# Last-round tail of the PNN kernel: row moves on the sync queue issued per chunk, PSUM banks of the final half-batch pieces reassigned, and the dense matmul moved earlier in the tensor order

A Trainium2 kernel in raw Bass, reviewed for correctness before it was run.

## The reference

~~~python
import numpy as np
import jax
import jax.numpy as jnp
def _softmax(x, axis=-1):
    return jax.nn.softmax(x, axis=axis)
def _gelu(x):
    return jax.nn.gelu(x, approximate=True)
def _silu(x):
    return jax.nn.silu(x)
def _sigmoid(x):
    return jax.nn.sigmoid(x)
def _layernorm(x, axis=-1, eps=1e-05):
    m = jnp.mean(x, axis=axis, keepdims=True)
    v = jnp.var(x, axis=axis, keepdims=True)
    return (x - m) / jnp.sqrt(v + eps)
def _scatter_add(tgt, idx, src, axis=0):
    return tgt.at[idx].add(src)
def _segment_sum(src, seg, n):
    return jax.ops.segment_sum(src, seg, n)
kernel_name = 'mk_rec_standalone_d1_rec_r8_b08e5a'
def setup_inputs(seed: int=0):
    np.random.seed(seed)
    _w = jnp.asarray
    def _rec_inputs():
        import jax
        import jax.numpy as jnp
        _rk = jax.random.key(seed)
        r_dense_inputs = -0.00338568 + 1.0005 * jax.random.normal(jax.random.fold_in(_rk, 1), (2048, 13), jnp.float32)
        r_sparse_inputs = jnp.stack([jax.random.randint(jax.random.fold_in(jax.random.fold_in(_rk, 2), 0), (2048,), 2, 12500, jnp.int32), jax.random.randint(jax.random.fold_in(jax.random.fold_in(_rk, 2), 1), (2048,), 1, 99999, jnp.int32), jax.random.randint(jax.random.fold_in(jax.random.fold_in(_rk, 2), 2), (2048,), 0, 12500, jnp.int32), jax.random.randint(jax.random.fold_in(jax.random.fold_in(_rk, 2), 3), (2048,), 5, 12500, jnp.int32), jax.random.randint(jax.random.fold_in(jax.random.fold_in(_rk, 2), 4), (2048,), 20, 99993, jnp.int32), jax.random.randint(jax.random.fold_in(jax.random.fold_in(_rk, 2), 5), (2048,), 0, 99993, jnp.int32), jax.random.randint(jax.random.fold_in(jax.random.fold_in(_rk, 2), 6), (2048,), 2, 99999, jnp.int32), jax.random.randint(jax.random.fold_in(jax.random.fold_in(_rk, 2), 7), (2048,), 2, 99995, jnp.int32), jax.random.randint(jax.random.fold_in(jax.random.fold_in(_rk, 2), 8), (2048,), 0, 99999, jnp.int32), jax.random.randint(jax.random.fold_in(jax.random.fold_in(_rk, 2), 9), (2048,), 2, 99986, jnp.int32), jax.random.randint(jax.random.fold_in(jax.random.fold_in(_rk, 2), 10), (2048,), 4, 99999, jnp.int32), jax.random.randint(jax.random.fold_in(jax.random.fold_in(_rk, 2), 11), (2048,), 15, 99999, jnp.int32), jax.random.randint(jax.random.fold_in(jax.random.fold_in(_rk, 2), 12), (2048,), 0, 99989, jnp.int32), jax.random.randint(jax.random.fold_in(jax.random.fold_in(_rk, 2), 13), (2048,), 5, 99990, jnp.int32), jax.random.randint(jax.random.fold_in(jax.random.fold_in(_rk, 2), 14), (2048,), 2, 99996, jnp.int32), jax.random.randint(jax.random.fold_in(jax.random.fold_in(_rk, 2), 15), (2048,), 3, 99994, jnp.int32), jax.random.randint(jax.random.fold_in(jax.random.fold_in(_rk, 2), 16), (2048,), 0, 99998, jnp.int32), jax.random.randint(jax.random.fold_in(jax.random.fold_in(_rk, 2), 17), (2048,), 13, 99998, jnp.int32), jax.random.randint(jax.random.fold_in(jax.random.fold_in(_rk, 2), 18), (2048,), 10, 12498, jnp.int32), jax.random.randint(jax.random.fold_in(jax.random.fold_in(_rk, 2), 19), (2048,), 0, 99999, jnp.int32), jax.random.randint(jax.random.fold_in(jax.random.fold_in(_rk, 2), 20), (2048,), 0, 99995, jnp.int32), jax.random.randint(jax.random.fold_in(jax.random.fold_in(_rk, 2), 21), (2048,), 1, 99998, jnp.int32), jax.random.randint(jax.random.fold_in(jax.random.fold_in(_rk, 2), 22), (2048,), 1, 99997, jnp.int32), jax.random.randint(jax.random.fold_in(jax.random.fold_in(_rk, 2), 23), (2048,), 2, 99989, jnp.int32), jax.random.randint(jax.random.fold_in(jax.random.fold_in(_rk, 2), 24), (2048,), 6, 12500, jnp.int32), jax.random.randint(jax.random.fold_in(jax.random.fold_in(_rk, 2), 25), (2048,), 2, 99995, jnp.int32)], axis=1)
        return (r_dense_inputs, r_sparse_inputs)
    r_dense_inputs, r_sparse_inputs = _rec_inputs()
    def _L0_rec_setup():
        import jax, jax.numpy as jnp
        import numpy as np
        FIELD_NUM = 26
        N_DENSE = 13
        EMBED_DIM = 32
        VOCAB = 12500
        HIDDEN = [256, 128, 64]
        BATCH = 2048
        key = jax.random.key(seed)
        ks = jax.random.split(key, 10)
        u = lambda k, shape, s=0.05: jax.random.uniform(k, shape, jnp.float32, -s, s)
        dense_inputs = jax.random.normal(ks[0], (BATCH, N_DENSE), jnp.float32)
        sparse_inputs = jax.random.randint(ks[1], (BATCH, FIELD_NUM), 0, VOCAB, jnp.int64)
        tables = u(ks[2], (FIELD_NUM, VOCAB, EMBED_DIM))
        w_z = u(ks[3], (FIELD_NUM, EMBED_DIM, HIDDEN[0]))
        w_p = u(ks[4], (FIELD_NUM, FIELD_NUM, HIDDEN[0]))
        l_b = u(ks[5], (HIDDEN[0],))
        W1 = u(ks[6], (HIDDEN[0] + N_DENSE, HIDDEN[1]))
        b1 = jnp.zeros((HIDDEN[1],), jnp.float32)
        Wf = u(ks[7], (HIDDEN[1], 1))
        bf = jnp.zeros((1,), jnp.float32)
        return dict(dense_inputs=dense_inputs, sparse_inputs=sparse_inputs, tables=tables, w_z=w_z, w_p=w_p, l_b=l_b, W1=W1, b1=b1, Wf=Wf, bf=bf)
    _L0_rec_all = _L0_rec_setup()
    _L0_rec_in = {k: v for k, v in _L0_rec_all.items() if k in ('tables', 'w_z', 'w_p', 'l_b', 'W1', 'b1', 'Wf', 'bf')}
    del _L0_rec_all
    return {'r_dense_inputs': r_dense_inputs, 'r_sparse_inputs': r_sparse_inputs, 'L0_rec_tables': _L0_rec_in['tables'], 'L0_rec_w_z': _L0_rec_in['w_z'], 'L0_rec_w_p': _L0_rec_in['w_p'], 'L0_rec_l_b': _L0_rec_in['l_b'], 'L0_rec_W1': _L0_rec_in['W1'], 'L0_rec_b1': _L0_rec_in['b1'], 'L0_rec_Wf': _L0_rec_in['Wf'], 'L0_rec_bf': _L0_rec_in['bf']}
def reference(r_dense_inputs, r_sparse_inputs, L0_rec_tables, L0_rec_w_z, L0_rec_w_p, L0_rec_l_b, L0_rec_W1, L0_rec_b1, L0_rec_Wf, L0_rec_bf):
    import jax
    import jax.numpy as jnp
    def _L0_rec_ref(dense_inputs, sparse_inputs, tables, w_z, w_p, l_b, W1, b1, Wf, bf):
        import jax, jax.numpy as jnp
        import numpy as np
        FIELD_NUM = 26
        N_DENSE = 13
        EMBED_DIM = 32
        VOCAB = 12500
        HIDDEN = [256, 128, 64]
        BATCH = 2048
        embed = tables[jnp.arange(FIELD_NUM)[None, :], sparse_inputs]
        z = embed
        p = jnp.einsum('bfe,bge->bfg', embed, embed)
        l_z = jnp.einsum('bfe,feh->bh', z, w_z)
        l_p = jnp.einsum('bfg,fgh->bh', p, w_p)
        l_1 = jax.nn.relu(jnp.concatenate([l_z + l_p + l_b, dense_inputs], axis=-1))
        h = jax.nn.relu(l_1 @ W1 + b1)
        return jax.nn.sigmoid(h @ Wf + bf)
    y = _L0_rec_ref(r_dense_inputs, r_sparse_inputs, L0_rec_tables, L0_rec_w_z, L0_rec_w_p, L0_rec_l_b, L0_rec_W1, L0_rec_b1, L0_rec_Wf, L0_rec_bf)
    return y
_drawn_inputs = setup_inputs
def setup_inputs(seed=0):
    import zlib
    import numpy as np
    out = dict(_drawn_inputs(seed))
    spreads = {'L0_rec_b1': (0.0, 0.668)}
    factors = {'r_dense_inputs': 7.863,
     'L0_rec_tables': 8.0,
     'L0_rec_w_z': 8.0,
     'L0_rec_w_p': 8.0,
     'L0_rec_l_b': 8.0,
     'L0_rec_W1': 6.393,
     'L0_rec_Wf': 7.371}
    for name, (base, spread) in spreads.items():
        noise = np.random.default_rng([zlib.crc32(name.encode()), seed]).standard_normal(out[name].shape)
        drawn = base * np.exp(spread * noise) if base else spread * noise
        out[name] = jnp.asarray(drawn.astype(out[name].dtype))
    for name, factor in factors.items():
        out[name] = (out[name] * factor).astype(out[name].dtype)
    return out
~~~

## The kernel before

This version passed the check below.

~~~python
from contextlib import ExitStack
import concourse.bass as bass
from concourse import mybir
F32 = mybir.dt.float32
I32 = mybir.dt.int32
U32 = mybir.dt.uint32
ALU = mybir.AluOpType
ACT = mybir.ActivationFunctionType
AX = mybir.AxisListType
P = 128
Q = 32
BANK = 512
DMA = 16
UNITS = [(0, 4), (4, 8), (8, 12), (12, 14), (14, 16)] + [(f, f + 1) for f in range(16, 26)]
STAGES = [(0, 4), (4, 8), (8, 10), (10, 12), (12, 13), (13, 14)] + [(f, f + 1) for f in range(14, 26)]
PAIRS = 351
def pnn_kernel(nc, dense, sparse, tables, w_z, w_low, w_high, l_b, W1, b1, Wf, bf, out):
    BATCH, NF = sparse.shape
    ND = dense.shape[1]
    _, VOCAB, E = tables.shape
    NP, H = w_low.shape
    H1 = W1.shape[1]
    TILES = BATCH // P
    PER = P // E
    CH = (NF + PER - 1) // PER
    LAST = NF - PER * (CH - 1)
    HALVES = H // P
    QUADS = P // Q
    K = BANK // P
    ROUNDS = TILES // K
    FIRST_TILES = K
    NU = len(UNITS)
    NS = len(STAGES)
    MOVED = CH - 1
    BLOCKS = 3
    PLACES = 3
    BLOCK = PLACES * Q
    LATE = LAST * E
    EARLY = NP - (P - LATE)
    TAIL = BLOCKS
    MOVES = [(0, 4), (4, MOVED), (MOVED, CH)]
    NM = len(MOVES)
    SP_MOVE = 1
    PAIR_MOVES = [(0, 2), (2, 3), (TAIL, TAIL + 1)]
    NPM = len(PAIR_MOVES)
    COPIES = 4
    POOL_STAGE = NS - 2
    HALF = K // 2
    PART = BANK // 2
    PRODS = 4
    def pairs_before(g):
        return g * (g + 1) // 2
    def stage_pairs(s):
        first, end = STAGES[s]
        return pairs_before(end) - pairs_before(first)
    def chunk_fields(j):
        return LAST if j == CH - 1 else PER
    def chunk_rows(j):
        return E * chunk_fields(j)
    def unit_of(f):
        return next(u for u, (first, end) in enumerate(UNITS) if first <= f < end)
    def move_of(j):
        return next(m for m, (first, end) in enumerate(MOVES) if first <= j < end)
    def pair_move_of(c):
        return next(m for m, (first, end) in enumerate(PAIR_MOVES) if first <= c < end)
    def block_rows(c):
        return min(EARLY - BLOCK * c, BLOCK) if c < TAIL else P
    def stage_of(f):
        return next(s for s, (first, end) in enumerate(STAGES) if first <= f < end)
    NPAIRS = pairs_before(NF)
    MOST = max(stage_pairs(s) for s in range(NS))
    assert E == Q and PER == QUADS and BATCH % (P * K) == 0 and ND <= Q and H1 == P
    assert NPAIRS == NP == PAIRS and BLOCK * (BLOCKS - 1) < EARLY <= BLOCK * BLOCKS and LATE == 2 * Q
    assert UNITS[-1][1] == STAGES[-1][1] == NF
    table_rows = tables.rearrange("f v e -> (f v) e")
    with ExitStack() as ctx:
        def sb(name, shape, dt=F32):
            return ctx.enter_context(nc.sbuf_tensor(name, shape, dt))
        def ps(name, shape):
            return ctx.enter_context(nc.psum_tensor(name, shape, F32))
        def sem(name):
            return ctx.enter_context(nc.semaphore(name))
        raw = sb("raw", [P, TILES, NF], I32)
        wrap = sb("wrap", [P, TILES, NF])
        bounded = sb("bounded", [P, TILES, NF])
        field_start = sb("field_start", [P, NF], I32)
        which = sb("which", [P, TILES, NF], U32)
        ident = sb("ident", [P, P])
        dense_in = sb("dense_in", [P, TILES, Q])
        dense_T = sb("dense_T", [ND, ROUNDS, QUADS, K, Q])
        wz = sb("wz", [P, MOVED, H])
        w_pair = sb("w_pair", [P, TAIL + 1, H])
        w_back = sb("w_back", [P, TAIL + 1, H])
        w1 = sb("w1", [P, HALVES, H1])
        w1_dense = sb("w1_dense", [ND, H1])
        wf = sb("wf", [H1, 1])
        lb_col = sb("lb_col", [P, HALVES])
        b1_col = sb("b1_col", [H1, 1])
        bf_one = sb("bf_one", [1, 1])
        rows = sb("rows", [P, 2, NF, K, E])
        rows_T = sb("rows_T", [P, CH, PER, K, Q])
        field_rows = sb("field_rows", [P, MOVED, QUADS, K, Q])
        prod = sb("prod", [P, PRODS, K * MOST * E])
        pairs = sb("pairs", [P, K, NP])
        pairs_T = sb("pairs_T", [P, TAIL + 1, K, PLACES, Q])
        pair_rows = sb("pair_rows", [P, TAIL + 1, QUADS, K, Q])
        hidden0 = sb("hidden0", [P, HALVES, BANK])
        hidden1 = sb("hidden1", [H1, BANK])
        scores = sb("scores", [1, BATCH])
        ps_copy = ps("ps_copy", [P, COPIES, PER, K, E])
        ps_h0 = ps("ps_h0", [P, HALVES, BANK])
        ps_h1 = ps("ps_h1", [P, BANK])
        ps_end = ps("ps_end", [P, BANK])
        raw_in = sem("raw_in")
        rest_in = sem("rest_in")
        dense_loaded = sem("dense_loaded")
        wz_in = sem("wz_in")
        w_pair_in = sem("w_pair_in")
        mlp_in = sem("mlp_in")
        start_made = sem("start_made")
        ident_zero = sem("ident_zero")
        ident_made = sem("ident_made")
        wrap_made = sem("wrap_made")
        bounded_made = sem("bounded_made")
        which_made = sem("which_made")
        dense_zeroed = sem("dense_zeroed")
        w_pair_made = sem("w_pair_made")
        dense_turned = sem("dense_turned")
        dense_made = sem("dense_made")
        landed = [[sem(f"landed_{r}_{u}") for u in range(NU)] for r in range(ROUNDS)]
        copied = sem("copied")
        multiplied = sem("multiplied")
        summed = sem("summed")
        pool_multiplied = sem("pool_multiplied")
        rows_moved = sem("rows_moved")
        last_rows_moved = sem("last_rows_moved")
        rows_turned = sem("rows_turned")
        rows_laid = sem("rows_laid")
        pairs_turned = sem("pairs_turned")
        pairs_laid = sem("pairs_laid")
        tail_turned = sem("tail_turned")
        lz_summed = sem("lz_summed")
        lp_summed = sem("lp_summed")
        hidden0_made = sem("hidden0_made")
        half_summed = sem("half_summed")
        half_made = sem("half_made")
        part_made = sem("part_made")
        h1_summed = sem("h1_summed")
        hidden1_made = sem("hidden1_made")
        logit_made = sem("logit_made")
        scored = sem("scored")
        stored = sem("stored")
        MLP_LOADS = 6
        PAIR_END = [BLOCK * PAIR_MOVES[0][1], BLOCK * PAIR_MOVES[1][1], NP]
        FIELD_END = [next(g for g in range(NF) if pairs_before(g + 1) >= end) for end in PAIR_END]
        def ps_copy_bank(c):
            return ps_copy[:, c, :, :, :].rearrange("p f k e -> p (f k e)")
        def products(n, s):
            first, end = STAGES[s]
            return prod[:, n % PRODS, 0:K * stage_pairs(s) * E].rearrange("p (k n e) -> p k n e", k=K, e=E)
        block = ctx.enter_context(nc.Block())
        @block.sync
        def _(sp):
            indices = sparse.rearrange("(p t) f -> p t f", t=TILES)
            sp.dma_start(raw[:, 0:FIRST_TILES, :], indices[:, 0:FIRST_TILES, :]).then_inc(raw_in, DMA)
            sp.dma_start(raw[:, FIRST_TILES:, :], indices[:, FIRST_TILES:, :]).then_inc(rest_in, DMA)
            sp.wait_ge(dense_zeroed, 1)
            sp.dma_start(dense_in[:, :, 0:ND], dense.rearrange("(p t) d -> p t d", t=TILES)).then_inc(dense_loaded, DMA)
            wz_rows = w_z.rearrange("f e h -> (f e) h")
            sp.dma_start(wz[:, :, :], wz_rows[0:MOVED * P, :].rearrange("(j p) h -> p j h", p=P)).then_inc(wz_in, DMA)
            sp.dma_start(w_pair[0:LATE, TAIL, :], wz_rows[MOVED * P:, :]).then_inc(wz_in, DMA)
            for w, w_dram in ((w_pair, w_low), (w_back, w_high)):
                sp.dma_start(w[0:BLOCK, 0:BLOCKS, :], w_dram[0:BLOCK * BLOCKS, :].rearrange("(c p) h -> p c h", p=BLOCK))\
                    .then_inc(w_pair_in, DMA)
                sp.dma_start(w[LATE:P, TAIL, :], w_dram[EARLY:NP, :]).then_inc(w_pair_in, DMA)
            sp.dma_start(w1[:, :, :], W1[0:H, :].rearrange("(c p) n -> p c n", p=P)).then_inc(mlp_in, DMA)
            sp.dma_start(w1_dense[:, :], W1[H:H + ND, :]).then_inc(mlp_in, DMA)
            sp.dma_start(wf[:, :], Wf[:, :]).then_inc(mlp_in, DMA)
            with nc.allow_non_contiguous_dma(reason="bias columns, a few hundred values"):
                sp.dma_start(lb_col[:, :], l_b.rearrange("(c p) -> p c", p=P)).then_inc(mlp_in, DMA)
                sp.dma_start(b1_col[:, :], b1.rearrange("(p o) -> p o", o=1)).then_inc(mlp_in, DMA)
            sp.dma_start(bf_one[:, :], bf.rearrange("(p o) -> p o", o=1)).then_inc(mlp_in, DMA)
            r = ROUNDS - 1
            first, end = MOVES[SP_MOVE]
            sp.wait_ge(rows_turned, CH * r + end)
            sp.wait_ge(lz_summed, MOVED * (r - 1) + end)
            for q in range(QUADS):
                for u in range(PER):
                    sp.dma_start(field_rows[Q * u:Q * (u + 1), first:end, q, :, :].rearrange("p c k b -> p c (k b)"),
                                 rows_T[Q * q:Q * (q + 1), first:end, u, :, :].rearrange("p c k b -> p c (k b)"))\
                        .then_inc(rows_moved, DMA)
            sp.wait_ge(rows_turned, CH * (r + 1))
            sp.wait_ge(lp_summed, (TAIL + 1) * r)
            for q in range(QUADS):
                for u in range(LAST):
                    sp.dma_start(pair_rows[Q * u:Q * (u + 1), TAIL, q, :, :].rearrange("p k b -> p (k b)"),
                                 rows_T[Q * q:Q * (q + 1), MOVED, u, :, :].rearrange("p k b -> p (k b)"))\
                        .then_inc(last_rows_moved, DMA)
            sp.wait_ge(scored, ROUNDS + 1)
            sp.dma_start(out.rearrange("b o -> o b"), scores[:, :]).then_inc(stored, DMA)
            sp.wait_ge(stored, DMA)
        @block.gpsimd
        def _(pool):
            nc.gpsimd.iota(field_start[:, :], pattern=[[VOCAB, NF]], base=0, channel_multiplier=0)\
                .then_inc(start_made, 1)
            nc.gpsimd.memset(ident[:, :], 0.0).then_inc(ident_zero, 1)
            pool.wait_ge(ident_zero, 1)
            nc.gpsimd.affine_select(out=ident[:, :], in_=ident[:, :], compare_op=ALU.not_equal, fill=1.0, base=0,
                                    pattern=[[-1, P]], channel_multiplier=1).then_inc(ident_made, 1)
            for r in range(ROUNDS):
                if r == 0:
                    pool.wait_ge(which_made, 1)
                if r == 1:
                    pool.wait_ge(which_made, 2)
                if r >= 2:
                    pool.wait_ge(multiplied, NS * (r - 1))
                    pool.wait_ge(rows_turned, CH * (r - 1))
                for f in range(NF):
                    for k in range(K):
                        t = K * r + k
                        nc.gpsimd.indirect_dma_start(
                            rows[:, r % 2, f, k, :], None, table_rows,
                            bass.IndirectOffsetOnAxis(ap=which[:, t, f:f + 1], axis=0),
                        ).then_inc(landed[r][unit_of(f)], DMA)
            r = ROUNDS - 1
            for s in range(POOL_STAGE, NS):
                low = 0 if s == POOL_STAGE else HALF
                n = NS * r + s
                first, end = STAGES[s]
                pool.wait_ge(landed[r][unit_of(end - 1)], DMA * K * (UNITS[unit_of(end - 1)][1] - UNITS[unit_of(end - 1)][0]))
                pool.wait_ge(summed, n - PRODS + 1)
                for g in range(first, end):
                    at = pairs_before(g) - pairs_before(first)
                    own = rows[:, r % 2, g, low:K, :].rearrange("p k (o e) -> p k o e", o=1)
                    ins = nc.gpsimd.tensor_tensor(products(n, s)[:, low:K, at:at + g + 1, :],
                                                  own.broadcast_to([P, K - low, g + 1, E]),
                                                  rows[:, r % 2, 0:g + 1, low:K, :].rearrange("p f k e -> p k f e"), ALU.mult)
                ins.then_inc(pool_multiplied, 1)
        @block.vector
        def _(dve):
            def indices(n, first, end):
                part = (slice(None), slice(first, end), slice(None))
                nc.vector.tensor_scalar(wrap[part], raw[part], 0.0, float(VOCAB), ALU.is_lt, ALU.mult)\
                    .then_inc(wrap_made, 1)
                dve.wait_ge(wrap_made, n)
                nc.vector.scalar_tensor_tensor(out=bounded[part], in0=raw[part], scalar=float(VOCAB - 1),
                                               in1=wrap[part], op0=ALU.min, op1=ALU.add).then_inc(bounded_made, 1)
                dve.wait_ge(bounded_made, n)
                starts = field_start[:, :].rearrange("p (o f) -> p o f", o=1).broadcast_to([P, end - first, NF])
                nc.vector.scalar_tensor_tensor(out=which[part], in0=bounded[part], scalar=0.0, in1=starts,
                                               op0=ALU.max, op1=ALU.add).then_inc(which_made, 1)
            def multiply(r, s):
                n = NS * r + s
                first, end = STAGES[s]
                skipped = 1 if r == ROUNDS - 1 and s > POOL_STAGE else 0
                dve.wait_ge(copied, NU * r + unit_of(end - 1) + 1 - skipped)
                if n >= PRODS:
                    dve.wait_ge(summed, n - PRODS + 1)
                tiles = HALF if skipped else K
                for g in range(first, end):
                    u = unit_of(g)
                    own = ps_copy[:, (NU * r + u) % COPIES, g - UNITS[u][0], 0:tiles, :].rearrange("p k (o e) -> p k o e", o=1)
                    at = pairs_before(g) - pairs_before(first)
                    ins = nc.vector.tensor_tensor(products(n, s)[:, 0:tiles, at:at + g + 1, :],
                                                  own.broadcast_to([P, tiles, g + 1, E]),
                                                  rows[:, r % 2, 0:g + 1, 0:tiles, :].rearrange("p f k e -> p k f e"), ALU.mult)
                ins.then_inc(multiplied, 1)
            def add_up(r, s):
                n = NS * r + s
                first, end = (pairs_before(g) for g in STAGES[s])
                if r == ROUNDS - 1 and s >= POOL_STAGE:
                    dve.wait_ge(pool_multiplied, s - POOL_STAGE + 1)
                    if s > POOL_STAGE:
                        dve.wait_ge(multiplied, n)
                else:
                    dve.wait_ge(multiplied, n + 1)
                if r and s == 0:
                    dve.wait_ge(pairs_turned, NPM * r)
                    dve.wait_ge(tail_turned, r)
                nc.vector.tensor_reduce(pairs[:, :, first:end], products(n, s), AX.X, ALU.add).then_inc(summed, 1)
            def turn_rows(r, j):
                n = chunk_fields(j)
                for u in range(unit_of(PER * j), unit_of(PER * j + n - 1) + 1):
                    first, end = UNITS[u]
                    dve.wait_ge(landed[r][u], DMA * K * (end - first))
                if r:
                    dve.wait_ge(rows_laid, NM * (r - 1) + move_of(j) + 1)
                nc.vector.transpose(rows_T[:, j, 0:n, :, :].rearrange("p f k b -> p (f k b)"),
                                    rows[:, r % 2, PER * j:PER * j + n, :, :].rearrange("p f k e -> p (f k e)"))\
                    .then_inc(rows_turned, 1)
            def turn_pairs(r, m):
                first, end = PAIR_MOVES[m]
                dve.wait_ge(summed, NS * r + stage_of(FIELD_END[m]) + 1)
                if r:
                    dve.wait_ge(pairs_laid, NPM * (r - 1) + m + 1)
                if first < TAIL:
                    nc.vector.transpose(pairs_T[:, first:end, :, :, :].rearrange("p c k u b -> p k c (u b)"),
                                        pairs[:, :, BLOCK * first:BLOCK * end].rearrange("p k (c x) -> p k c x", x=BLOCK))\
                        .then_inc(pairs_turned, 1)
                else:
                    nc.vector.transpose(pairs_T[:, TAIL, :, 0:LAST, :].rearrange("p k u b -> p k (u b)"),
                                        pairs[:, :, EARLY:NP]).then_inc(pairs_turned, 1)
            def lay_tail(r):
                if r:
                    dve.wait_ge(lp_summed, (TAIL + 1) * r)
                for u in range(LAST):
                    for q in range(QUADS // 2):
                        ins = nc.vector.transpose(pair_rows[LATE + Q * u:LATE + Q * (u + 1), TAIL, q, :, :],
                                                  pairs[Q * q:Q * (q + 1), :, EARLY + Q * u:EARLY + Q * (u + 1)])
                ins.then_inc(tail_turned, 1)
            def make_hidden0_half(r):
                dve.wait_ge(half_summed, HALVES)
                nc.vector.tensor_scalar(hidden0[:, 1, :], ps_h0[:, 1, :], lb_col[:, 1:2], 0.0, ALU.add, ALU.max)\
                    .then_inc(half_made, 1)
            def make_hidden1_part():
                dve.wait_ge(h1_summed, ROUNDS + 1)
                dve.wait_ge(logit_made, ROUNDS - 1)
                nc.vector.tensor_scalar(hidden1[:, PART:], ps_copy_bank(0)[:, 0:PART], b1_col[:, 0:1], 0.0, ALU.add, ALU.max)\
                    .then_inc(part_made, 1)
            dve.wait_ge(raw_in, DMA)
            dve.wait_ge(start_made, 1)
            indices(1, 0, FIRST_TILES)
            nc.vector.memset(dense_in[:, :, :], 0.0).then_inc(dense_zeroed, 1)
            dve.wait_ge(rest_in, DMA)
            indices(2, FIRST_TILES, TILES)
            dve.wait_ge(dense_turned, 1)
            for u in range(K):
                ins = nc.vector.tensor_scalar(dense_T[:, :, :, u, :],
                                              ps_end[Q * u:Q * u + ND, :].rearrange("d (r q b) -> d r q b", q=QUADS, b=Q),
                                              0.0, None, ALU.max)
            ins.then_inc(dense_made, 1)
            dve.wait_ge(w_pair_in, 4 * DMA)
            nc.vector.tensor_tensor(w_pair[0:BLOCK, 0:BLOCKS, :], w_pair[0:BLOCK, 0:BLOCKS, :],
                                    w_back[0:BLOCK, 0:BLOCKS, :], ALU.add)
            nc.vector.tensor_tensor(w_pair[LATE:P, TAIL, :], w_pair[LATE:P, TAIL, :], w_back[LATE:P, TAIL, :], ALU.add)\
                .then_inc(w_pair_made, 1)
            for r in range(ROUNDS):
                for s in range(NS + 1):
                    if s < NS:
                        for j in range(CH):
                            if s == stage_of(UNITS[unit_of(PER * j + chunk_fields(j) - 1)][0]):
                                turn_rows(r, j)
                        if r < ROUNDS - 1 or s != POOL_STAGE:
                            multiply(r, s)
                    if s:
                        add_up(r, s - 1)
                        for m in range(NPM):
                            if stage_of(FIELD_END[m]) == s - 1:
                                turn_pairs(r, m)
                lay_tail(r)
            make_hidden0_half(ROUNDS - 1)
            make_hidden1_part()
        @block.scalar
        def _(act):
            def copy_fields(r, u):
                first, end = UNITS[u]
                n = NU * r + u - COPIES
                if n >= 0:
                    act.wait_ge(multiplied, NS * (n // NU) + stage_of(UNITS[n % NU][1] - 1) + 1)
                act.wait_ge(landed[r][u], DMA * K * (end - first))
                nc.scalar.copy(ps_copy[:, (NU * r + u) % COPIES, 0:end - first, :, :],
                               rows[:, r % 2, first:end, :, :]).then_inc(copied, 1)
            def lay_rows(r, m, q):
                first, end = MOVES[m]
                if q == 0:
                    act.wait_ge(rows_turned, CH * r + end)
                    if r:
                        act.wait_ge(lz_summed, MOVED * (r - 1) + end)
                for u in range(PER):
                    ins = nc.scalar.copy(field_rows[Q * u:Q * (u + 1), first:end, q, :, :],
                                         rows_T[Q * q:Q * (q + 1), first:end, u, :, :])
                if q == QUADS - 1:
                    ins.then_inc(rows_laid, 1)
            def lay_last_rows(r):
                act.wait_ge(rows_turned, CH * (r + 1))
                if r:
                    act.wait_ge(lp_summed, (TAIL + 1) * r)
                for q in range(QUADS):
                    for u in range(LAST):
                        ins = nc.scalar.copy(pair_rows[Q * u:Q * (u + 1), TAIL, q, :, :],
                                             rows_T[Q * q:Q * (q + 1), MOVED, u, :, :])
                ins.then_inc(rows_laid, 1)
            def lay_pairs(r, m, u):
                first, end = PAIR_MOVES[m]
                if u == 0:
                    act.wait_ge(pairs_turned, NPM * r + m + 1)
                    if r:
                        act.wait_ge(lp_summed, (TAIL + 1) * (r - 1) + end)
                for q in range(QUADS):
                    ins = nc.scalar.copy(pair_rows[Q * u:Q * (u + 1), first:end, q, :, :],
                                         pairs_T[Q * q:Q * (q + 1), first:end, :, u, :])
                if u == PLACES - 1:
                    ins.then_inc(pairs_laid, 1)
            def lay_last_pairs(r):
                act.wait_ge(pairs_turned, NPM * (r + 1))
                for u in range(LAST):
                    for q in range(QUADS // 2, QUADS):
                        ins = nc.scalar.copy(pair_rows[LATE + Q * u:LATE + Q * (u + 1), TAIL, q, :, :],
                                             pairs_T[Q * q:Q * (q + 1), TAIL, :, u, :])
                ins.then_inc(pairs_laid, 1)
            def make_hidden0(r):
                if r == 0:
                    act.wait_ge(mlp_in, DMA * MLP_LOADS)
                else:
                    act.wait_ge(h1_summed, r)
                if r < ROUNDS - 1:
                    act.wait_ge(lp_summed, (TAIL + 1) * (r + 1))
                else:
                    act.wait_ge(half_summed, 1)
                for h in range(HALVES if r < ROUNDS - 1 else 1):
                    nc.scalar.activation(hidden0[:, h, :], ps_h0[:, h, :], ACT.Relu, bias=lb_col[:, h:h + 1])\
                        .then_inc(hidden0_made, 1)
            def make_hidden1(r):
                act.wait_ge(h1_summed, r + 1)
                if r:
                    act.wait_ge(logit_made, r)
                columns = slice(0, PART if r == ROUNDS - 1 else BANK)
                nc.scalar.activation(hidden1[:, columns], ps_h1[:, columns], ACT.Relu, bias=b1_col[:, 0:1])\
                    .then_inc(hidden1_made, 1)
            def make_scores(r):
                act.wait_ge(logit_made, r + 1)
                places = scores[:, :].rearrange("o (q b t) -> o q t b", q=QUADS, t=TILES)[:, :, K * r:K * (r + 1), :]
                nc.scalar.activation(places, ps_end[0:1, :].rearrange("o (q t b) -> o q t b", q=QUADS, b=Q), ACT.Sigmoid,
                                     bias=bf_one[:, 0:1]).then_inc(scored, 1)
            def make_scores_part(p):
                act.wait_ge(logit_made, ROUNDS + p)
                bank = ps_copy_bank(1) if p else ps_end
                half = QUADS // 2
                places = scores[:, :].rearrange("o (q b t) -> o q t b", q=QUADS, t=TILES)\
                    [:, half * p:half * (p + 1), K * (ROUNDS - 1):, :]
                nc.scalar.activation(places, bank[0:1, 0:PART].rearrange("o (q t b) -> o q t b", q=half, b=Q), ACT.Sigmoid,
                                     bias=bf_one[:, 0:1]).then_inc(scored, 1)
            for r in range(ROUNDS):
                for u, (first, end) in enumerate(UNITS):
                    if r < ROUNDS - 1 or STAGES[POOL_STAGE][0] != first:
                        copy_fields(r, u)
                    if r and first == 0:
                        lay_last_pairs(r - 1)
                        make_hidden0(r - 1)
                    if r and first == 4:
                        make_hidden1(r - 1)
                    if r and first == 8:
                        make_scores(r - 1)
                    if first in (14, 16, 17, 18):
                        lay_rows(r, 0, (14, 16, 17, 18).index(first))
                    if 20 <= first < 23:
                        lay_pairs(r, 0, first - 20)
                    if first == 23 and r < ROUNDS - 1:
                        lay_rows(r, SP_MOVE, 0)
                    if first == 24 and r < ROUNDS - 1:
                        lay_rows(r, SP_MOVE, 1)
                if r < ROUNDS - 1:
                    for q in range(2, QUADS):
                        lay_rows(r, SP_MOVE, q)
                for u in range(PLACES):
                    lay_pairs(r, 1, u)
                if r < ROUNDS - 1:
                    lay_last_rows(r)
            lay_last_pairs(ROUNDS - 1)
            make_hidden0(ROUNDS - 1)
            make_hidden1(ROUNDS - 1)
            for p in range(HALVES):
                make_scores_part(p)
        @block.tensor
        def _(pe):
            pe.wait_ge(ident_made, 1)
            pe.wait_ge(dense_loaded, DMA)
            for g in range(TILES // QUADS):
                ins = nc.tensor.transpose(ps_end[:, g * P:(g + 1) * P],
                                          dense_in[:, QUADS * g:QUADS * (g + 1), :].rearrange("p t d -> p (t d)"),
                                          ident[:, :])
            ins.then_inc(dense_turned, 1)
            pe.wait_ge(dense_made, 1)
            def sum_lz(r, j):
                if r == 0 and j == 0:
                    pe.wait_ge(wz_in, DMA * 2)
                if r and j == 0:
                    pe.wait_ge(hidden0_made, HALVES * r)
                if r == ROUNDS - 1 and move_of(j) == SP_MOVE:
                    pe.wait_ge(rows_moved, DMA * QUADS * PER)
                else:
                    pe.wait_ge(rows_laid, NM * r + move_of(j) + 1)
                for h in range(HALVES):
                    ins = nc.tensor.matmul(ps_h0[:, h, :], wz[:, j, h * P:(h + 1) * P],
                                           field_rows[:, j, :, :, :].rearrange("p q t b -> p (q t b)"),
                                           start=(j == 0), stop=False)
                ins.then_inc(lz_summed, 1)
            def sum_lp(r, c):
                if r == 0 and c == 0:
                    pe.wait_ge(w_pair_made, 1)
                pe.wait_ge(pairs_laid, NPM * r + pair_move_of(c) + 1)
                if c == TAIL:
                    if r < ROUNDS - 1:
                        pe.wait_ge(rows_laid, NM * (r + 1))
                    else:
                        pe.wait_ge(last_rows_moved, DMA * QUADS * LAST)
                    pe.wait_ge(tail_turned, r + 1)
                n = block_rows(c)
                for h in range(HALVES):
                    ins = nc.tensor.matmul(ps_h0[:, h, :], w_pair[0:n, c, h * P:(h + 1) * P],
                                           pair_rows[0:n, c, :, :, :].rearrange("p q t b -> p (q t b)"),
                                           start=False, stop=(c == TAIL))
                    if r == ROUNDS - 1 and c == TAIL:
                        ins.then_inc(half_summed, 1)
                if r < ROUNDS - 1 or c < TAIL:
                    ins.then_inc(lp_summed, 1)
            def sum_dense(r):
                if r == 0:
                    pe.wait_ge(mlp_in, DMA * MLP_LOADS)
                else:
                    pe.wait_ge(hidden1_made, r)
                columns = dense_T[:, r, :, :, :].rearrange("d q t b -> d (q t b)")
                if r < ROUNDS - 1:
                    nc.tensor.matmul(ps_h1[:, :], w1_dense[:, :], columns, start=True, stop=False)
                else:
                    pe.wait_ge(multiplied, NS * ROUNDS - 1)
                    nc.tensor.matmul(ps_h1[:, 0:PART], w1_dense[:, :], columns[:, 0:PART], start=True, stop=False)
                    nc.tensor.matmul(ps_copy_bank(0)[:, 0:PART], w1_dense[:, :], columns[:, PART:], start=True, stop=False)
            def sum_h1(r):
                for h in range(HALVES):
                    pe.wait_ge(hidden0_made, HALVES * r + h + 1)
                    ins = nc.tensor.matmul(ps_h1[:, :], w1[:, h, :], hidden0[:, h, :], start=False, stop=(h == HALVES - 1))
                ins.then_inc(h1_summed, 1)
            def sum_h1_parts():
                for h in range(HALVES):
                    if h:
                        pe.wait_ge(half_made, 1)
                    else:
                        pe.wait_ge(hidden0_made, HALVES * (ROUNDS - 1) + 1)
                    for p in range(HALVES):
                        bank = ps_copy_bank(0) if p else ps_h1
                        ins = nc.tensor.matmul(bank[:, 0:PART], w1[:, h, :], hidden0[:, h, PART * p:PART * (p + 1)],
                                               start=False, stop=(h == HALVES - 1))
                        if h == HALVES - 1:
                            ins.then_inc(h1_summed, 1)
            def sum_logit_part(p):
                if p:
                    pe.wait_ge(part_made, 1)
                else:
                    pe.wait_ge(hidden1_made, ROUNDS)
                    pe.wait_ge(scored, ROUNDS - 1)
                bank = ps_copy_bank(1) if p else ps_end
                nc.tensor.matmul(bank[0:1, 0:PART], wf[:, :], hidden1[:, PART * p:PART * (p + 1)], start=True, stop=True)\
                    .then_inc(logit_made, 1)
            def sum_logit(r):
                pe.wait_ge(hidden1_made, r + 1)
                if r:
                    pe.wait_ge(scored, r)
                nc.tensor.matmul(ps_end[0:1, :], wf[:, :], hidden1[:, :], start=True, stop=True).then_inc(logit_made, 1)
            for r in range(ROUNDS):
                for j in range(*MOVES[0]):
                    sum_lz(r, j)
                for c in range(*PAIR_MOVES[0]):
                    sum_lp(r, c)
                if r < ROUNDS - 1:
                    for j in range(*MOVES[1]):
                        sum_lz(r, j)
                for c in range(*PAIR_MOVES[1]):
                    sum_lp(r, c)
                sum_dense(r)
                if r == ROUNDS - 1:
                    for j in range(*MOVES[1]):
                        sum_lz(r, j)
                sum_lp(r, TAIL)
                if r < ROUNDS - 1:
                    sum_h1(r)
                    sum_logit(r)
            sum_h1_parts()
            for p in range(HALVES):
                sum_logit_part(p)
_INS = ['r_dense_inputs', 'r_sparse_inputs', 'L0_rec_tables', 'L0_rec_w_z', 'w_low', 'w_high', 'L0_rec_l_b',
        'L0_rec_W1', 'L0_rec_b1', 'L0_rec_Wf', 'L0_rec_bf']
def kernel(**inputs):
    import numpy as _np
    import concourse.bacc as _bacc
    from concourse import mybir as _mybir
    from concourse.bass_utils import run_bass_kernel_spmd as _run
    w_p = _np.asarray(inputs['L0_rec_w_p'])
    places = [(f, g) for g in range(w_p.shape[0]) for f in range(g + 1)]
    w_low = _np.zeros((PAIRS, w_p.shape[2]), w_p.dtype)
    w_high = _np.zeros_like(w_low)
    for i, (f, g) in enumerate(places):
        w_low[i] = w_p[f, g]
        if f < g:
            w_high[i] = w_p[g, f]
    laid = dict(inputs, w_low=w_low, w_high=w_high)
    nc = _bacc.Bacc("TRN2", target_bir_lowering=False, num_devices=1)
    arrays, args = {}, []
    for name in _INS:
        a = _np.ascontiguousarray(laid[name])
        arrays[f"in_{name}"] = a
        args.append(nc.dram_tensor(f"in_{name}", a.shape, _mybir.dt.from_np(a.dtype), kind="ExternalInput").ap())
    batch = inputs['r_dense_inputs'].shape[0]
    args.append(nc.dram_tensor("out_0", (batch, 1), _mybir.dt.float32, kind="ExternalOutput").ap())
    pnn_kernel(nc, *args)
    r = _run(nc, [arrays], core_ids=[0])
    return r.results[0]["out_0"]
~~~

## The change

The change shortens the end of the last round. The sync queue moves field chunks 4 and 5 one at a time, so the tensor engine can start on chunk 4 before chunk 5 is turned and moved. The second half of the first MLP layer accumulates in `ps_end`, which is free once round 2 is scored. The two last logits go to banks 0 and 1 of `ps_copy`, so the dense matmul no longer waits for the last multiply and can run earlier in every round.

~~~diff
--- before.py
+++ after.py
@@ -180,16 +180,16 @@
                 sp.dma_start(lb_col[:, :], l_b.rearrange("(c p) -> p c", p=P)).then_inc(mlp_in, DMA)
                 sp.dma_start(b1_col[:, :], b1.rearrange("(p o) -> p o", o=1)).then_inc(mlp_in, DMA)
             sp.dma_start(bf_one[:, :], bf.rearrange("(p o) -> p o", o=1)).then_inc(mlp_in, DMA)
             r = ROUNDS - 1
-            first, end = MOVES[SP_MOVE]
-            sp.wait_ge(rows_turned, CH * r + end)
-            sp.wait_ge(lz_summed, MOVED * (r - 1) + end)
-            for q in range(QUADS):
-                for u in range(PER):
-                    sp.dma_start(field_rows[Q * u:Q * (u + 1), first:end, q, :, :].rearrange("p c k b -> p c (k b)"),
-                                 rows_T[Q * q:Q * (q + 1), first:end, u, :, :].rearrange("p c k b -> p c (k b)"))\
-                        .then_inc(rows_moved, DMA)
+            for j in range(*MOVES[SP_MOVE]):
+                sp.wait_ge(rows_turned, CH * r + j + 1)
+                sp.wait_ge(lz_summed, MOVED * (r - 1) + j + 1)
+                for q in range(QUADS):
+                    for u in range(PER):
+                        sp.dma_start(field_rows[Q * u:Q * (u + 1), j, q, :, :].rearrange("p k b -> p (k b)"),
+                                     rows_T[Q * q:Q * (q + 1), j, u, :, :].rearrange("p k b -> p (k b)"))\
+                            .then_inc(rows_moved, DMA)
             sp.wait_ge(rows_turned, CH * (r + 1))
             sp.wait_ge(lp_summed, (TAIL + 1) * r)
             for q in range(QUADS):
                 for u in range(LAST):
@@ -314,9 +314,9 @@
                     .then_inc(half_made, 1)
             def make_hidden1_part():
                 dve.wait_ge(h1_summed, ROUNDS + 1)
                 dve.wait_ge(logit_made, ROUNDS - 1)
-                nc.vector.tensor_scalar(hidden1[:, PART:], ps_copy_bank(0)[:, 0:PART], b1_col[:, 0:1], 0.0, ALU.add, ALU.max)\
+                nc.vector.tensor_scalar(hidden1[:, PART:], ps_end[:, 0:PART], b1_col[:, 0:1], 0.0, ALU.add, ALU.max)\
                     .then_inc(part_made, 1)
             dve.wait_ge(raw_in, DMA)
             dve.wait_ge(start_made, 1)
             indices(1, 0, FIRST_TILES)
@@ -423,13 +423,12 @@
                 nc.scalar.activation(places, ps_end[0:1, :].rearrange("o (q t b) -> o q t b", q=QUADS, b=Q), ACT.Sigmoid,
                                      bias=bf_one[:, 0:1]).then_inc(scored, 1)
             def make_scores_part(p):
                 act.wait_ge(logit_made, ROUNDS + p)
-                bank = ps_copy_bank(1) if p else ps_end
                 half = QUADS // 2
                 places = scores[:, :].rearrange("o (q b t) -> o q t b", q=QUADS, t=TILES)\
                     [:, half * p:half * (p + 1), K * (ROUNDS - 1):, :]
-                nc.scalar.activation(places, bank[0:1, 0:PART].rearrange("o (q t b) -> o q t b", q=half, b=Q), ACT.Sigmoid,
+                nc.scalar.activation(places, ps_copy_bank(p)[0:1, 0:PART].rearrange("o (q t b) -> o q t b", q=half, b=Q), ACT.Sigmoid,
                                      bias=bf_one[:, 0:1]).then_inc(scored, 1)
             for r in range(ROUNDS):
                 for u, (first, end) in enumerate(UNITS):
                     if r < ROUNDS - 1 or STAGES[POOL_STAGE][0] != first:
@@ -476,9 +475,9 @@
                     pe.wait_ge(wz_in, DMA * 2)
                 if r and j == 0:
                     pe.wait_ge(hidden0_made, HALVES * r)
                 if r == ROUNDS - 1 and move_of(j) == SP_MOVE:
-                    pe.wait_ge(rows_moved, DMA * QUADS * PER)
+                    pe.wait_ge(rows_moved, DMA * QUADS * PER * (j + 1 - MOVES[SP_MOVE][0]))
                 else:
                     pe.wait_ge(rows_laid, NM * r + move_of(j) + 1)
                 for h in range(HALVES):
                     ins = nc.tensor.matmul(ps_h0[:, h, :], wz[:, j, h * P:(h + 1) * P],
@@ -512,11 +511,11 @@
                 columns = dense_T[:, r, :, :, :].rearrange("d q t b -> d (q t b)")
                 if r < ROUNDS - 1:
                     nc.tensor.matmul(ps_h1[:, :], w1_dense[:, :], columns, start=True, stop=False)
                 else:
-                    pe.wait_ge(multiplied, NS * ROUNDS - 1)
+                    pe.wait_ge(scored, r)
                     nc.tensor.matmul(ps_h1[:, 0:PART], w1_dense[:, :], columns[:, 0:PART], start=True, stop=False)
-                    nc.tensor.matmul(ps_copy_bank(0)[:, 0:PART], w1_dense[:, :], columns[:, PART:], start=True, stop=False)
+                    nc.tensor.matmul(ps_end[:, 0:PART], w1_dense[:, :], columns[:, PART:], start=True, stop=False)
             def sum_h1(r):
                 for h in range(HALVES):
                     pe.wait_ge(hidden0_made, HALVES * r + h + 1)
                     ins = nc.tensor.matmul(ps_h1[:, :], w1[:, h, :], hidden0[:, h, :], start=False, stop=(h == HALVES - 1))
@@ -527,9 +526,9 @@
                         pe.wait_ge(half_made, 1)
                     else:
                         pe.wait_ge(hidden0_made, HALVES * (ROUNDS - 1) + 1)
                     for p in range(HALVES):
-                        bank = ps_copy_bank(0) if p else ps_h1
+                        bank = ps_end if p else ps_h1
                         ins = nc.tensor.matmul(bank[:, 0:PART], w1[:, h, :], hidden0[:, h, PART * p:PART * (p + 1)],
                                                start=False, stop=(h == HALVES - 1))
                         if h == HALVES - 1:
                             ins.then_inc(h1_summed, 1)
@@ -537,11 +536,10 @@
                 if p:
                     pe.wait_ge(part_made, 1)
                 else:
                     pe.wait_ge(hidden1_made, ROUNDS)
-                    pe.wait_ge(scored, ROUNDS - 1)
-                bank = ps_copy_bank(1) if p else ps_end
-                nc.tensor.matmul(bank[0:1, 0:PART], wf[:, :], hidden1[:, PART * p:PART * (p + 1)], start=True, stop=True)\
+                    pe.wait_ge(multiplied, NS * ROUNDS - 1)
+                nc.tensor.matmul(ps_copy_bank(p)[0:1, 0:PART], wf[:, :], hidden1[:, PART * p:PART * (p + 1)], start=True, stop=True)\
                     .then_inc(logit_made, 1)
             def sum_logit(r):
                 pe.wait_ge(hidden1_made, r + 1)
                 if r:
@@ -551,17 +549,13 @@
                 for j in range(*MOVES[0]):
                     sum_lz(r, j)
                 for c in range(*PAIR_MOVES[0]):
                     sum_lp(r, c)
-                if r < ROUNDS - 1:
-                    for j in range(*MOVES[1]):
-                        sum_lz(r, j)
+                sum_dense(r)
+                for j in range(*MOVES[1]):
+                    sum_lz(r, j)
                 for c in range(*PAIR_MOVES[1]):
                     sum_lp(r, c)
-                sum_dense(r)
-                if r == ROUNDS - 1:
-                    for j in range(*MOVES[1]):
-                        sum_lz(r, j)
                 sum_lp(r, TAIL)
                 if r < ROUNDS - 1:
                     sum_h1(r)
                     sum_logit(r)
~~~

## The check

The check is the build for the chip, then a run in the instruction-level simulator with its race detector on. The run must end, and the outputs must be finite and agree with the reference within bounds. The ways it can end:

A. it passes
B. a data race: two accesses to the same memory (SBUF, PSUM or DRAM) that nothing orders, a PSUM bank conflict among them
C. a semaphore race: a wait that different increments can meet, or an increment or clear that is not ordered with a wait and can change what the wait sees
D. deadlock or hang: instructions wait on each other for ever, whether the build finds the cycle, the simulator stops, or the run times out
E. NaN or inf turns up in an output or on the way
F. wrong values: finite, but they differ from the reference by more than the check allows
G. a read of memory that was never written or still holds another tile's data, or an access out of bounds
H. the build refuses the kernel: no space, an operand or instruction that the hardware rules do not allow, or a check of the builder such as low-precision accumulation
I. the chip stops the program with an error

## The review, before the run

Numbers used: ROUNDS=4, K=4, QUADS=4, PER=4, CH=7, MOVED=6, NU=15, NS=18, MOVES[1]=(4,6), PART=256.

**`rows_moved` (least trusted).** The sync queue now issues 16 DMAs for j=4 and 16 for j=5, all with `.then_inc(rows_moved, DMA)`. PE waits `DMA * QUADS * PER * (j + 1 - MOVES[SP_MOVE][0])`, which is 256 for j=4 and 512 for j=5.

Before the j=5 batch, SP waits only on `rows_turned` ≥ 27 and `lz_summed` ≥ 18. Both come from DVE and PE work. Neither says that the j=4 DMAs have landed.

All 32 DMAs can therefore be in flight together, and a j=5 increment can count toward 256 while a j=4 piece is still outstanding. The Trainium skill's "DMA: Bandwidth & Descriptors" page says completion is not FIFO per issuing engine. It also says two in-flight DMAs on one semaphore can satisfy an intermediate wait early.

PE's read of `field_rows[:, 4]` is then not ordered behind all 16 writes. The old code waited for the full 256, which only the complete set could reach.

Every other DMA semaphore here is waited at its full total: `wz_in` 2, `w_pair_in` 4, `mlp_in` 6, `last_rows_moved` 8, `dense_loaded` 1, `stored` 1, each `landed[r][u]`. `raw_in` and `rest_in` are kept separate. The 256 wait is the only partial one. The 512 wait is sound.

**SP-side guards.** `rows_turned` ≥ 26 and 27 match turns j=4 and j=5 of round 3. `lz_summed` ≥ 17 and 18 match round 2's reads of the same chunks, since PE keeps j=0..5 order. Source and destination slices are both [32,128]. Safe.

**`ps_end`.** `make_scores(2)` is the last ACT reader before the new use. `pe.wait_ge(scored, r)` with r=3 covers rounds 0 to 2. The dense matmul opens columns 0:256 with `start=True`, and `sum_h1_parts` accumulates there. No other start touches that bank in between. DVE reads it after `h1_summed` ≥ 5 (3 rounds plus 2 parts). Safe.

**`ps_copy` banks 0 and 1.** In round 3, unit 11 (field 22) uses bank 56%4=0 and unit 12 (field 23) uses 57%4=1. Unit 13 is skipped and unit 14 uses bank 3. DVE's multiplies total 54+17=71, and `pe.wait_ge(multiplied, NS * ROUNDS - 1)` waits for exactly 71. Every copy into those banks and every read of them is finished before the logits write. p=1 inherits the wait by PE program order. ACT reads after `logit_made` ≥ 4 and 5. Safe.

**`ps_h1`.** The earlier `sum_dense(r)` still waits `hidden1_made` ≥ r, so ACT has read the previous round. The later parts add into the same columns. Safe.

**Deadlock.** `make_hidden1(r-1)` and `make_scores(r-1)` run on ACT at units starting at fields 4 and 8. That is before `lay_rows(r, 0, ...)` at 14 to 18, which PE already needed for its first chunk. In round 3, chunks 4 and 5 now precede pair block 2. SP depends only on DVE turns and round-2 sums, so no cycle forms. SP's final wait of 5 on `scored` equals 3+2.

**Matmul order and numerics.** `ps_h0` still starts at j=0 and stops at TAIL. `lp_summed` still follows c order. Only fp32 summation order changes, in the last round.

**Bounds and initialisation.** Scores take 256 columns per part from row 0, which the matching logit matmul writes. Shapes agree.

The remaining doubt is how the detector labels the partial wait: as an ambiguous semaphore wait, as an unordered write and read of `field_rows`, or not at all if it treats one queue's DMAs as completing in order.

A 0.19, B 0.09, C 0.66, D 0.02, E 0.005, F 0.01, G 0.01, H 0.01, I 0.005.

Forecast: C

## The result

The version failed with a semaphore race.

~~~text
SemaphoreRace: SP (I-88) increments semaphore 180:rows_moved from 256 to 272 and is not ordered after PE (I-2620)'s wait for it >= 256, which can be met by SP (I-70) (incremented it to 16), SP (I-71) (incremented it to 32), SP (I-72) (incremented it to 48), SP (I-73) (incremented it to 64), SP (I-74) (incremented it to 80), SP (I-75) (incremented it to 96), SP (I-76) (incremented it to 112), SP (I-77) (incremented it to 128), SP (I-78) (incremented it to 144), SP (I-79) (incremented it to 160), SP (I-80) (incremented it to 176), SP (I-81) (incremented it to 192), SP (I-82) (incremented it to 208), SP (I-83) (incremented it to 224), SP (I-84) (incremented it to 240), SP (I-85) (incremented it to 256) and also by SP (I-71) (incremented it to 32), SP (I-72) (incremented it to 48), SP (I-73) (incremented it to 64), SP (I-74) (incremented it to 80), SP (I-75) (incremented it to 96), SP (I-76) (incremented it to 112), SP (I-77) (incremented it to 128), SP (I-78) (incremented it to 144), SP (I-79) (incremented it to 160), SP (I-80) (incremented it to 176), SP (I-81) (incremented it to 192), SP (I-82) (incremented it to 208), SP (I-83) (incremented it to 224), SP (I-84) (incremented it to 240), SP (I-85) (incremented it to 256) and this update: on hardware the wait may pass after either.
~~~

## The repair

A later version passed the same check. Against the failing version:

~~~diff
--- before.py
+++ after.py
@@ -132,7 +132,7 @@
         multiplied = sem("multiplied")
         summed = sem("summed")
         pool_multiplied = sem("pool_multiplied")
-        rows_moved = sem("rows_moved")
+        rows_moved = [sem(f"rows_moved_{j}") for j in range(*MOVES[SP_MOVE])]
         last_rows_moved = sem("last_rows_moved")
         rows_turned = sem("rows_turned")
         rows_laid = sem("rows_laid")
@@ -188,7 +188,7 @@
                     for u in range(PER):
                         sp.dma_start(field_rows[Q * u:Q * (u + 1), j, q, :, :].rearrange("p k b -> p (k b)"),
                                      rows_T[Q * q:Q * (q + 1), j, u, :, :].rearrange("p k b -> p (k b)"))\
-                            .then_inc(rows_moved, DMA)
+                            .then_inc(rows_moved[j - MOVES[SP_MOVE][0]], DMA)
             sp.wait_ge(rows_turned, CH * (r + 1))
             sp.wait_ge(lp_summed, (TAIL + 1) * r)
             for q in range(QUADS):
@@ -476,7 +476,7 @@
                 if r and j == 0:
                     pe.wait_ge(hidden0_made, HALVES * r)
                 if r == ROUNDS - 1 and move_of(j) == SP_MOVE:
-                    pe.wait_ge(rows_moved, DMA * QUADS * PER * (j + 1 - MOVES[SP_MOVE][0]))
+                    pe.wait_ge(rows_moved[j - MOVES[SP_MOVE][0]], DMA * QUADS * PER)
                 else:
                     pe.wait_ge(rows_laid, NM * r + move_of(j) + 1)
                 for h in range(HALVES):
~~~

## Why

**The fault.** Two batches of DMAs share one semaphore, and PE waits for a value part way up that only the first batch is meant to supply. The lines are these:

- on the sync queue, the new loop `for j in range(*MOVES[SP_MOVE]):` with `.then_inc(rows_moved, DMA)` for both chunks;
- on PE, `pe.wait_ge(rows_moved, DMA * QUADS * PER * (j + 1 - MOVES[SP_MOVE][0]))`.

`MOVES[1]` is (4, 6), so the loop runs for j=4 and j=5. Each trip issues QUADS * PER = 16 DMAs of 16 counts, which is 256. PE waits for 256 before it reads `field_rows[:, 4]`, and for 512 before `field_rows[:, 5]`.

**How the message arises.** The tool lists SP I-70 to I-85 as the increments to 16 through 256. That is sixteen, the whole j=4 batch. I-86 and I-87 fit the two `sp.wait_ge` lines at the top of the j=5 trip. I-88, which goes from 256 to 272, is then the first DMA of that trip.

Those two waits ask for `rows_turned` ≥ 21 + 5 + 1 = 27 and `lz_summed` ≥ 12 + 5 + 1 = 18. The first is raised by DVE. The second is complete once PE has summed chunk 5 of round 2. Neither follows PE's round-3 wait for 256, and neither says that a j=4 DMA has landed.

To the detector, I-88 may therefore count while I-70 is outstanding. I-71 to I-85 give 15 × 16 = 240, and I-88 makes it 256. That is the second set in the message. PE would pass with one [32, 128] piece of chunk 4 not yet written.

In the version before, the sixteen DMAs carried both chunks, and 256 was the full total. No smaller set of the increments could reach it. The split turned that total into a partial value.

**The repair.** All three hunks belong to the fix, and nothing in it is unrelated:

- `rows_moved = [sem(f"rows_moved_{j}") for j in range(*MOVES[SP_MOVE])]` makes one semaphore per chunk.
- `.then_inc(rows_moved[j - MOVES[SP_MOVE][0]], DMA)` sends each batch to its own semaphore.
- `pe.wait_ge(rows_moved[j - MOVES[SP_MOVE][0]], DMA * QUADS * PER)` waits for 256 on that semaphore, the most it ever reaches.

This cures the fault. A wait for chunk 4 can now be met only by all sixteen j=4 DMAs, so PE's read is ordered after every write of that chunk. Both batches may still be in flight together, so the overlap that the split was meant to give is kept.

The repair leaves the move to `ps_end`, the logits in `ps_copy_bank(p)` and the earlier `sum_dense(r)` as they were. The later version passes with them in place, so they were not the cause and hid no second failure of this check.

**Not settled.** The run stopped at the semaphore report. It does not show whether the simulator would also have reported an unordered access to `field_rows`, or whether any value would have been wrong. The message prints one substitution, I-88 for I-70; no others are shown. No run shows one shared semaphore kept together with an added wait on the sync queue.

## On a chip

It could do harm: PE could read a piece of `field_rows[:, 4]` that still holds round 2's rows and give wrong scores with no error. The Trainium skill's "DMA: Bandwidth & Descriptors" page says that DMAs of one issuing engine need not complete in order, and reports stale data on trn2 when two DMAs in flight shared one semaphore. Whether the window opens here is not shown: chunks 4 and 5 are turned at stages 11 and 15 of the round, so the first batch may well have landed before the second is issued.

## The review in hindsight

The review forecast the right letter for the right reason. The deciding step was to ask what holds back the j=5 batch and to put numbers on it: "SP waits only on `rows_turned` ≥ 27 and `lz_summed` ≥ 18", neither of which says "that the j=4 DMAs have landed". From there it concluded that "a j=5 increment can count toward 256 while a j=4 piece is still outstanding", which is the substitution the tool printed.

Comparing the 256 wait with the other DMA semaphores, each waited at its full total, singled out the one partial wait. Clearing the 512 wait was also right, since 512 is the total. The bank reassignment and the reordering on PE, which it marked safe, stand unchanged in the version that passed.

It kept 0.19 for a pass in case the detector took one queue's DMAs to complete in order. The message shows that it does not: it lets I-88 count without I-70.

## What to carry to other kernels

When one batch of DMAs is split so that a consumer can start earlier, recheck every wait on its semaphore. A value that was the full total may have become a partial one, which later DMAs can help to reach. Issue order on one queue does not order completions, so give each group that is waited for separately its own semaphore and wait for that group's full count. To test a partial wait, look for something that holds back the next increment until the earlier DMAs have landed or the wait has passed; a guard on other engines' progress that shows neither does not do that.
